# A change to a kernel

A Trainium2 kernel in raw Bass. Each change is traced through the code before it is run; then its result is given, and at the end why.

## The inputs

From the reference program:

~~~python
kernel_name = 'mk_conv_preact_d4_conv_nchw1024_r4_d78267'
~~~

The reference program's inputs, by name, type and shape:

~~~text
x: float32 [8, 256, 32, 32]
L0_conv_in_proj_w: float32 [768, 256]
L0_conv_in_proj_b: float32 [768]
L0_conv_dw_w: float32 [256, 1, 3]
L0_conv_dw_b: float32 [256]
L0_conv_dbc_w: float32 [34, 256]
L0_conv_dbc_b: float32 [34]
L0_conv_A_log: float32 [2, 8]
L0_conv_Dparam: float32 [2]
L0_conv_mobius: float32 [2, 4]
L0_conv_out_proj_w: float32 [256, 256]
L0_conv_out_proj_b: float32 [256]
L1_conv_gate_w: float32 [8, 256]
L1_conv_w1: float32 [8, 256, 256]
L1_conv_w2: float32 [8, 256, 256]
L1_conv_w3: float32 [8, 256, 256]
L2_conv_ow1: float32 [512, 256, 3, 3]
L2_conv_ob1: float32 [512]
L2_conv_w1: float32 [64, 256, 1, 1]
L2_conv_g1: float32 [64]
L2_conv_b1: float32 [64]
L2_conv_m1: float32 [64]
L2_conv_v1: float32 [64]
L2_conv_ow2: float32 [128, 64, 3, 3]
L2_conv_ob2: float32 [128]
L2_conv_w2: float32 [64, 64, 3, 3]
L2_conv_g2: float32 [64]
L2_conv_b2: float32 [64]
L2_conv_m2: float32 [64]
L2_conv_v2: float32 [64]
L2_conv_ow3: float32 [128, 64, 3, 3]
L2_conv_ob3: float32 [128]
L2_conv_w3: float32 [256, 64, 1, 1]
L2_conv_g3: float32 [256]
L2_conv_b3: float32 [256]
L2_conv_m3: float32 [256]
L2_conv_v3: float32 [256]
L3_conv_weights: float32 [256, 64]
~~~

## The kernel

This version passes the check below. Parts that the changes do not touch are left out, as marked.

~~~python
from contextlib import ExitStack
import concourse.bass as bass
from concourse import mybir
F32 = mybir.dt.float32
BF16 = mybir.dt.bfloat16
F32R = mybir.dt.float32r
ALU = mybir.AluOpType
ACT = mybir.ActivationFunctionType
AX = mybir.AxisListType.X
P = 128
B = 8
C = 256
KC = C // P
SIDE = 32
N = SIDE * SIDE
NT = N // P
HALF = 512
NH = N // HALF
PAD = SIDE + 2
HEADS = 2
S = 8
ROWS = 3 * S
DBC = 1 + 2 * S
E = 8
CM = 64
BLK = 32
NG = BLK // 4
# ... lines 28 to 33 stand in the diff
class Stage:
    def __init__(self, nc, ctx, tag):
        self.nc, self.ctx, self.tag, self.sems = nc, ctx, tag, {}
    def sb(self, name, shape, dt=F32):
        return self.ctx.enter_context(self.nc.sbuf_tensor(f"{self.tag}_{name}", shape, dt))
    def sem(self, name):
        if name not in self.sems:
            self.sems[name] = self.ctx.enter_context(self.nc.semaphore(f"{self.tag}_{name}"))
        return self.sems[name]
    def clear(self):
        for s in self.sems.values():
            self.nc.gpsimd.sem_clear(s)
        self.nc.all_engine_barrier()
class Chain:
    def __init__(self, eng, sem):
        self.eng, self.sem, self.n = eng, sem, 0
    def __call__(self, ins):
# ... lines 51 to 57 stand in the diff
        link(ins)
# ... lines 59 to 81 stand in the diff
                            ALU.pow).then_inc(st.sem("rstd"), 1)
def normalise(nc, out, x, moments, k):
    return nc.vector.tensor_scalar(out, x, moments[:, k, 3:4], moments[:, k, 7:8], ALU.subtract, ALU.mult)
def split_vector(nc, link, parts, full, rest):
    link(nc.vector.tensor_copy(parts[0], full))
    link(nc.vector.tensor_tensor(rest, full, parts[0], ALU.subtract))
    link(nc.vector.tensor_copy(parts[1], rest))
    return nc.vector.tensor_tensor(parts[2], rest, parts[1], ALU.subtract)
def image(ap, b):
    return ap[bass.ds(b, 1), :, :].rearrange("a (k p) n -> (a p) k n", p=P)
def build_scan_layer(nc, t, ps, xcur):
    with ExitStack() as ctx:
        st = Stage(nc, ctx, "l0")
        sem = st.sem
        sel = st.sb("sel", [3 * ROWS, ROWS, P], BF16)
        forward = st.sb("forward", [P, HEADS, NT, N], BF16)
        backward = st.sb("backward", [P, HEADS, NT, N], BF16)
        average = st.sb("average", [P, P])
        ident = st.sb("ident", [P, P])
        minus_half = st.sb("minus_half", [P, 4])
        in_w = st.sb("in_w", [P, KC, 3 * C])
        out_w = st.sb("out_w", [P, KC, C])
# ... lines 104 to 111 left out
        with ExitStack() as own:
            so = Stage(nc, own, "order")
# ... lines 114 to 126 left out
            loaded, chain = so.sem("loaded"), so.sem("chain")
            loads = [
# ... lines 129 to 147 left out
            with nc.Block() as block:
                n_loads = len(loads) + len(cols) + len(rest)
                @block.sync
                def _(sp):
                    for dst, src in loads:
                        sp.dma_start(dst[:, 0:src.shape[-1]], src).then_inc(loaded, 16)
                    for dst, name in cols:
                        sp.dma_start(dst[:, N:N + NT], t[name]).then_inc(loaded, 16)
                    for dst, src in rest:
                        sp.dma_start(dst, src).then_inc(loaded, 16)
                    sp.wait_ge(loaded, 16 * n_loads)
                @block.scalar
                def _(act):
                    act.wait_ge(loaded, 16 * n_loads)
                    nc.scalar.activation(decay[:, :, :], decay[:, :, :], ACT.Exp).then_inc(so.sem("decay_exp"), 1)
                @block.gpsimd
                def _(pool):
                    nc.gpsimd.memset(minus_half[:, :], -0.5).then_inc(so.sem("const"), 1)
                    nc.gpsimd.memset(ones[:, :], 1.0).then_inc(so.sem("const"), 1)
                    nc.gpsimd.memset(sc[:, :, 5], 0.5).then_inc(so.sem("const"), 1)
                    pool.wait_ge(so.sem("const"), 3)
                    pool.wait_ge(so.sem("det"), 1)
                    nc.gpsimd.tensor_tensor(sc[:, :, 4], sc[:, :, 4], sc[:, :, 5], ALU.pow).then_inc(so.sem("root"), 1)
                @block.vector
                def _(dve):
                    link = Chain(dve, chain)
                    tt, ts, stt = nc.vector.tensor_tensor, nc.vector.tensor_scalar, nc.vector.scalar_tensor_tensor
                    dve.wait_ge(so.sem("const"), 3)
                    dve.wait_ge(loaded, 16 * n_loads)
# ... lines 177 to 232 left out
                def _(pe):
                    pe.wait_ge(so.sem("const"), 3)
                    for h in range(HEADS):
                        pe.wait_ge(so.sem("diag_ready"), h + 1)
                        for c_ in range(NT):
                            ins = nc.tensor.matmul(ps[:, c_ * P:(c_ + 1) * P], ones[:, :], diag[:, c_, :],
                                                   start=True, stop=True)
                        ins.then_inc(so.sem("ranks_used"), 1)
            so.clear()
        x = st.sb("x", [P, KC, N])
        xn = st.sb("xn", [P, KC, N])
        stats = st.sb("stats", [P, KC, 6 * NH])
        moments = st.sb("moments", [P, KC, 8])
# ... lines 246 to 262 left out
        with nc.Fori(0, B) as b:
            with nc.Block() as block:
                @block.sync
                def _(sp):
                    sp.dma_start(x[:, :, :], image(t["x"], b)).then_inc(sem("x_loaded"), 16)
                    sp.wait_ge(sem("new_x"), KC)
                    sp.dma_start(image(xcur, b), x[:, :, :]).then_inc(sem("stored"), 16)
                    sp.wait_ge(sem("stored"), 16)
# ... lines 271 to 285 left out
                def _(act):
                    link = Chain(act, sem("act_chain"))
                    parts = [ssm[:, 0, 1:N + 1], ssm[:, 1, 1:N + 1], res[:, 0, :], res[:, 1, :], gate[:, 0, :], gate[:, 1, :]]
# ... lines 289 to 325 left out
                def _(dve):
                    link = Chain(dve, sem("dve_chain"))
                    tt, ts, stt = nc.vector.tensor_tensor, nc.vector.tensor_scalar, nc.vector.scalar_tensor_tensor
                    dve.wait_ge(sem("x_loaded"), 16)
                    norm_stats_vector(nc, dve, st, link, x, stats, moments, ps[:, 7 * HALF:8 * HALF])
                    for k in range(KC):
                        normalise(nc, xn[:, k, :], x[:, k, :], moments, k).then_inc(sem("xn_ready"), 1)
# ... lines 333 to 372 left out
                    for i in range(HEADS * S):
# ... lines 374 to 380 left out
                        nc.vector.tensor_tensor_scan(states[:, i % 2, :], ps[:, 0:2 * HALF], dbx[:, i % 2, :], 0.0,
                                                     ALU.mult, ALU.add).then_inc(sem("da_used"), 1)
# ... lines 383 to 389 left out
                    for h in range(HEADS):
                        stt(acc[:, h, :], xp[:, h, :], skip[:, h:h + 1], acc[:, h, :], ALU.mult,
                            ALU.add).then_inc(sem("y_ready"), 1)
# ... lines 393 to 398 left out
                    for h in range(HEADS):
# ... lines 400 to 403 left out
                        tt(xn[:, h, :], xn[:, h, :], res[:, h, :], ALU.add).then_inc(sem("mixed"), 1)
                    for m in range(KC):
                        dve.wait_ge(sem("out_ready"), m + 1)
                        tt(x[:, m, :], x[:, m, :], xf[:, m, :], ALU.add).then_inc(sem("new_x"), 1)
                @block.tensor
                def _(pe):
                    norm_stats_tensor(nc, pe, st, moments, average, ps[:, 7 * HALF:8 * HALF])
                    pe.wait_ge(sem("xn_ready"), KC)
# ... lines 412 to 445 left out
                    for h in range(HEADS):
                        pe.wait_ge(sem("xt3_ready"), h + 1)
                        for j in range(NH):
                            if h:
                                pe.wait_ge(sem("xp_ready"), j + 1)
                            else:
                                pe.wait_ge(sem("rows_p_ready"), NH + j + 1)
# ... lines 453 to 459 left out
                    for i in range(HEADS * S):
                        h, s = divmod(i, S)
                        for q, bank, ready, used in ((S + s, 2, "db_spread", "db_used"), (s, 0, "da_spread", "da_used"),
# ... lines 463 to 465 left out
                            for j in range(NH):
                                lo = (bank + j) * HALF
                                ins = nc.tensor.matmul(ps[:, lo:lo + HALF], sel[:, q, :],
# ... lines 469 to 471 left out
                    for h in range(HEADS):
                        pe.wait_ge(sem("y_ready"), h + 1)
                        for c_ in range(NT):
                            lo = h * N + c_ * P
                            ins = nc.tensor.transpose(ps[:, lo:lo + P], acc[:, h, c_ * P:(c_ + 1) * P], ident[:, :])
                        ins.then_inc(sem("y_turned"), 1)
                    for h in range(HEADS):
                        pe.wait_ge(sem("yt3_ready"), h + 1)
                        for j in range(NH):
                            lo = (4 + 2 * h + j) * HALF
                            for c_ in range(NT):
                                for i in range(3):
                                    ins = nc.tensor.matmul(ps[:, lo:lo + HALF], xt3[:, h, i, c_ * P:(c_ + 1) * P],
                                                           backward[:, h, c_, j * HALF:(j + 1) * HALF],
                                                           start=(c_ == 0 and i == 0), stop=(c_ == NT - 1 and i == 2))
                        ins.then_inc(sem("y_moved"), 1)
                    pe.wait_ge(sem("mixed"), HEADS)
                    for m in range(KC):
                        for j in range(NH):
                            for k in range(KC):
                                lo = m * N + j * HALF
                                ins = nc.tensor.matmul(ps[:, lo:lo + HALF], out_w[:, k, m * P:(m + 1) * P],
# ... lines 494 to 514 stand in the diff
        left = st.sb("left", [P, NT, E])
        work = st.sb("work", [P, NT, E])
        first = st.sb("first", [P, NT, E])
        best = st.sb("best", [P, NT, 6])
# ... lines 519 to 668 stand in the diff
        self.pos = st.sb("pos", [parts, N])
        self.parts2 = st.sb("parts2", [parts, 2, 2, N], F32R)
    def vector(self, nc, link, i, off, bias, grid):
        stt, ts = nc.vector.scalar_tensor_tensor, nc.vector.tensor_scalar
        high, low = (self.parts2[:, i % 2, j, :] for j in range(2))
        link(stt(self.pos[:, :], off, bias, grid, ALU.add, ALU.add))
        link(ts(self.pos[:, :], self.pos[:, :], 0.0, float(SIDE - 1), ALU.max, ALU.min))
        link(nc.vector.tensor_copy(high, self.pos[:, :]))
        return nc.vector.tensor_tensor(low, self.pos[:, :], high.bitcast(F32), ALU.subtract)
    def stored(self, q, i):
        return self.parts2[q * BLK:(q + 1) * BLK, i % 2, :, :].bitcast(F32)
def padded_rows(pad, j, tap):
# ... lines 681 to 690 stand in the diff
        sem = st.sem
        ow = st.sb("ow", [P, 2, KC, 9, 2, C], F32R)
        ob = st.sb("ob", [P, 2 * KC])
        grid = st.sb("grid", [P, 2, N])
        average = st.sb("average", [P, P])
        minus_half = st.sb("minus_half", [P, 4])
        pad = st.sb("pad", [P, IMGS, 2, KC, PAD, PAD], F32R)
        with ExitStack() as own:
            staged = own.enter_context(nc.sbuf_tensor("ow_staged", [P, KC, 9, 2, C], F32))
            ow_src = t["ow1"].rearrange("(k p) a y c -> p k a y c", p=P)
            loads = [
                (staged[:, 0], ow_src[:, 0]), (staged[:, 1], ow_src[:, 1]), (ob[:, :], t["ob1"]),
                (grid[:, 0, :], t["row_of"].partition_broadcast(P)), (grid[:, 1, :], t["col_of"].partition_broadcast(P)),
                (average[:, :], t["average"]),
            ]
            with nc.Block() as block:
                @block.sync
                def _(sp):
                    for dst, src in loads:
                        sp.dma_start(dst, src).then_inc(sem("loaded"), 16)
                @block.vector
                def _(dve):
                    link = Chain(dve, sem("dve_chain"))
                    dve.wait_ge(sem("loaded"), 16 * len(loads))
                    link(split_pair(nc, link, ow[:, 0], ow[:, 1], staged[:, :, :, :, :]))
                @block.gpsimd
                def _(pool):
                    nc.gpsimd.memset(minus_half[:, :], -0.5).then_inc(sem("const"), 1)
                    nc.gpsimd.memset(pad[:, :, :, :, :, :].bitcast(F32), 0.0).then_inc(sem("const"), 1)
                    pool.wait_ge(sem("const"), 2)
            st.clear()
        x = st.sb("x", [P, IMGS, KC, N])
        stats = st.sb("stats", [P, KC, 6 * NH])
        moments = st.sb("moments", [P, KC, 8])
        co = Coordinates(st, P)
        kinds = [(m, k, y) for m in range(IMGS) for k in range(KC) for y in range(2)]
        with nc.Fori(0, B // IMGS) as turn:
            b0 = turn * IMGS
            with nc.Block() as block:
                @block.sync
                def _(sp):
                    for m in range(IMGS):
                        sp.dma_start(x[:, m], image(xcur, b0 + m)).then_inc(sem(f"x_loaded{m}"), 16)
                    for m in range(IMGS):
                        sp.wait_ge(sem("xn_ready"), KC * (m + 1))
                        sp.dma_start(dense[bass.ds((b0 + m) * C, C), :].rearrange("(k p) n -> p k n", p=P),
                                     x[:, m]).then_inc(sem("stored"), 16)
                    for i, (m, k, y) in enumerate(kinds):
                        sp.wait_ge(sem("coords_ready"), i + 1)
                        for q in range(P // BLK):
                            blk = (b0 + m) * (C // BLK) + k * (P // BLK) + q
                            sp.dma_start(coords[bass.ds(blk, 1), y, :, :, :].rearrange("a s p n -> (a p) s n"),
                                         co.stored(q, i)).then_inc(sem(f"coords_stored{i}"), 16)
                    for i in range(len(kinds)):
                        sp.wait_ge(sem(f"coords_stored{i}"), 16 * (P // BLK))
                    sp.wait_ge(sem("stored"), 16 * IMGS)
                @block.gpsimd
                def _(pool):
                    for m in range(IMGS):
                        norm_stats_pool(nc, pool, st, moments, minus_half, m)
                @block.vector
                def _(dve):
                    link = Chain(dve, sem("dve_chain"))
                    for m in range(IMGS):
                        dve.wait_ge(sem(f"x_loaded{m}"), 16)
                        norm_stats_vector(nc, dve, st, link, x[:, m], stats, moments, ps[:, 7 * HALF:8 * HALF], m)
                        for k in range(KC):
                            normalise(nc, x[:, m, k, :], x[:, m, k, :], moments, k).then_inc(sem("xn_ready"), 1)
                            dve.wait_ge(sem("xn_ready"), m * KC + k + 1)
                            inner = [pad[:, m, i, k, 1:SIDE + 1, 1:SIDE + 1] for i in range(2)]
                            split_pair(nc, link, inner[0], inner[1], x[:, m, k, :].rearrange("p (y w) -> p y w", w=SIDE))\
                                .then_inc(sem("split_ready"), 1)
# ... lines 763 to 772 left out
                def _(pe):
                    for i, (m, k, y) in enumerate(kinds):
                        if i < IMGS:
                            norm_stats_tensor(nc, pe, st, moments, average, ps[:, 7 * HALF:8 * HALF], i)
                        if k == 0 and y == 0:
                            pe.wait_ge(sem("split_ready"), KC * (m + 1))
# ... lines 779 to 790 left out
def build_gather(nc, t, ps, dense, coords, gathered, blocks, tag):
    with ExitStack() as ctx:
        st = Stage(nc, ctx, tag)
        sem = st.sem
        spread_f = st.sb("spread_f", [P, 2, NG, P])
        spread = st.sb("spread", [P, 2, NG, P], F32R)
        fold = st.sb("fold", [P, NG, BLK])
        index = st.sb("index", [P, 1])
# ... lines 799 to 804 left out
        loads = [(spread_f[:, :, :, :], t["sel_spread"]), (fold[:, :, :], t["sel_fold"]), (index[:, :], t["minus_index"])]
        with nc.Block() as block:
            @block.sync
            def _(sp):
                for dst, src in loads:
                    sp.dma_start(dst, src).then_inc(sem("loaded"), 16)
            @block.vector
            def _(dve):
                dve.wait_ge(sem("loaded"), 16 * len(loads))
                nc.vector.tensor_copy(spread[:, :, :, :], spread_f[:, :, :, :]).then_inc(sem("spread_const"), 1)
                dve.wait_ge(sem("spread_const"), 1)
            @block.gpsimd
            def _(pool):
                nc.gpsimd.memset(img[:, :, :, :], 0.0).then_inc(sem("const"), 1)
                pool.wait_ge(sem("const"), 1)
        st.clear()
        steps = [(s, j, g, u) for s in range(SETS) for j in range(NH) for g in range(NG) for u in range(UNITS)]
        n = len(steps)
        per = NG * UNITS
        with nc.Fori(0, blocks // (SETS * UNITS)) as turn:
            n0 = turn * (SETS * UNITS)
            with nc.Block() as block:
                @block.sync
                def _(sp):
                    for s in range(SETS):
                        sp.dma_start(coord[:, s, :, :].bitcast(F32), coords[bass.ds(n0 + s * UNITS, UNITS), :, :, :, :]
                                     .rearrange("a y s p n -> (y s p) a n")).then_inc(sem(f"coord_loaded{s}"), 16)
                        src = dense[bass.ds((n0 + s * UNITS) * BLK, UNITS * BLK), :]\
# ... lines 833 to 941 left out
def build_middle(nc, t, ps, gathered, dense, coords, n):
    with ExitStack() as ctx:
        st = Stage(nc, ctx, f"o{n}")
        sem = st.sem
# ... lines 946 to 951 left out
        minus_half = st.sb("minus_half", [P, 1])
# ... lines 953 to 955 left out
        loads = [
# ... lines 957 to 963 left out
            def _(sp):
                for dst, src in loads:
                    sp.dma_start(dst, src).then_inc(sem("loaded"), 16)
            @block.gpsimd
            def _(pool):
                nc.gpsimd.memset(minus_half[:, :], -0.5).then_inc(sem("const"), 1)
                nc.gpsimd.memset(stack[:, :, :, :], 0.0).then_inc(sem("const"), 1)
                if n == 3:
                    nc.gpsimd.memset(x[:, :, :, :], 0.0).then_inc(sem("const"), 1)
                pool.wait_ge(sem("const"), n)
                pool.wait_ge(sem("bn_var"), 1)
                nc.gpsimd.tensor_tensor(bn[:, 3:4], bn[:, 2:3], minus_half[:, :], ALU.pow).then_inc(sem("bn_root"), 1)
            @block.vector
            def _(dve):
                dve.wait_ge(sem("loaded"), 16 * len(loads))
                link = Chain(dve, sem("dve_chain"))
                batch_norm_setup(nc, dve, link, sem, cols[:, :].unsqueeze(2), bn[:, :].unsqueeze(2), minus_half)
        st.clear()
        rows = HALF // SIDE
        with nc.Fori(0, B // PASS) as turn:
            b0 = turn * PASS
            with nc.Block() as block:
                @block.sync
                def _(sp):
                    for m in range(PASS):
# ... lines 989 to 992 left out
                        else:
                            src = gathered[bass.ds(b * CM, CM), :].rearrange("p (y w) -> p y w", w=SIDE)
# ... lines 995 to 1001 left out
                                     stack[0:CM, m, 1:SIDE + 1, 1:SIDE + 1]).then_inc(sem("stored"), 16)
# ... lines 1003 to 1009 left out
                    sp.wait_ge(sem("stored"), 16 * PASS)
                @block.scalar
                def _(act):
                    for m in range(PASS):
                        act.wait_ge(sem("conv_ready"), m + 1)
                        lo = (m % 2) * HALF
                        for j in range(NH):
                            for r in range(2):
                                part = slice(j * CM, (j + 1) * CM)
# ... lines 1019 to 1025 left out
                    link = Chain(dve, sem("dve_chain"))
# ... lines 1027 to 1062 left out
def build_last(nc, t, ps, xcur, gathered, out):
    with ExitStack() as ctx:
        st = Stage(nc, ctx, "l3")
        sem = st.sem
        w3 = st.sb("w3", [CM, C])
# ... lines 1068 to 1070 left out
        average = st.sb("average", [P, P])
        minus_half = st.sb("minus_half", [P, 4])
        x = st.sb("x", [P, KC, N])
        xn = st.sb("xn", [P, KC, N])
        stats = st.sb("stats", [P, KC, 6 * NH])
        moments = st.sb("moments", [P, KC, 8])
        h = st.sb("h", [CM, N])
        r = st.sb("r", [P, KC, N])
        loads = [
# ... lines 1080 to 1084 left out
            def _(sp):
                for dst, src in loads:
                    sp.dma_start(dst, src).then_inc(sem("loaded"), 16)
                sp.wait_ge(sem("loaded"), 16 * len(loads))
            @block.gpsimd
            def _(pool):
                nc.gpsimd.memset(minus_half[:, :], -0.5).then_inc(sem("const"), 1)
                pool.wait_ge(sem("const"), 1)
                pool.wait_ge(sem("bn_var"), 1)
                nc.gpsimd.tensor_tensor(bn[:, 3], bn[:, 2], minus_half[:, 0:KC], ALU.pow).then_inc(sem("bn_root"), 1)
            @block.vector
            def _(dve):
                dve.wait_ge(sem("loaded"), 16 * len(loads))
                link = Chain(dve, sem("dve_chain"))
                batch_norm_setup(nc, dve, link, sem, cols, bn, minus_half)
# ... lines 1100 to 1103 left out
                def _(sp):
                    sp.dma_start(h[:, :], gathered[bass.ds(b * CM, CM), :]).then_inc(sem("h_loaded"), 16)
                    sp.dma_start(x[:, :, :], image(xcur, b)).then_inc(sem("x_loaded"), 16)
                    sp.wait_ge(sem("new_x"), KC)
                    sp.dma_start(image(out, b), x[:, :, :]).then_inc(sem("stored"), 16)
                    sp.wait_ge(sem("stored"), 16)
                @block.gpsimd
                def _(pool):
                    norm_stats_pool(nc, pool, st, moments, minus_half)
                @block.scalar
                def _(act):
                    for m in range(KC):
                        act.wait_ge(sem("wide_ready"), m + 1)
                        nc.scalar.activation(r[:, m, :], ps[:, m * N:(m + 1) * N], ACT.Relu, bias=bn[:, 1, m:m + 1],
                                             scale=bn[:, 0, m:m + 1]).then_inc(sem("relu_ready"), 1)
                @block.vector
                def _(dve):
                    link = Chain(dve, sem("dve_chain"))
                    tt = nc.vector.tensor_tensor
                    dve.wait_ge(sem("x_loaded"), 16)
# ... lines 1124 to 1128 left out
                        normalise(nc, xn[:, k, :], x[:, k, :], moments, k).then_inc(sem("xn_ready"), 1)
                    for m in range(KC):
                        dve.wait_ge(sem("last_ready"), m + 1)
                        tt(x[:, m, :], ps[:, m * N:(m + 1) * N], x[:, m, :], ALU.add).then_inc(sem("new_x"), 1)
# ... lines 1133 to 1142 left out
                    pe.wait_ge(sem("xn_ready"), KC)
# ... lines 1144 to 1151 left out
LAYERS = "0123"
def kernel_program(nc, t, out):
    with ExitStack() as ctx:
        def dram(name, shape, dt=F32):
            return nc.dram_tensor(name, shape, dt, kind="Internal").ap()
        ps = ctx.enter_context(nc.psum_tensor("ps", [P, 8 * HALF], F32))
# ... lines 1158 to 1165 left out
        src = t["x"] if LAYERS == "23" else xcur
# ... lines 1167 to 1176 left out
def constants():
# ... lines 1178 to 1188 left out
    sel_experts = np.zeros((3 * E, E, P), np.float32)
    for e in range(E):
        sel_experts[e::E, e, :] = 1
    spread = np.zeros((P, 2, NG, P), np.float32)
# ... lines 1193 to 1257 left out
~~~

## The check

Each version is built for the chip and then run in the instruction-level simulator with its race detector on. The run must end, and the outputs must be finite and agree with the reference within bounds. A version can fail by a data race, a semaphore race, a deadlock, NaN or inf, wrong values, a read of memory that it has not written, or a refusal by the build. The simulator fills memory that was never written with NaN and refuses most reads of bytes that still belong to an earlier tile.

## Change 1, to the kernel above

~~~diff
--- before.py
+++ after.py
@@ -28,6 +28,7 @@
 UNITS = P // BLK
 SETS = 2
 IMGS = 2
+EXPERT_IMGS = 4
 PASS = 4
 GN_EPS = 1e-5
 BN_EPS = 1e-5
@@ -51,7 +52,7 @@
         self.n += 1
         ins.then_inc(self.sem, 1)
         self.eng.wait_ge(self.sem, self.n)
-def norm_stats_vector(nc, dve, st, link, x, stats, moments, psum, m=0):
+def norm_begin(nc, st, link, x, stats, moments):
     for k in range(KC):
         for h in range(NH):
             ins = nc.vector.bn_stats(stats[:, k, 6 * h:6 * h + 6], x[:, k, h * HALF:(h + 1) * HALF])
@@ -59,23 +60,33 @@
     for k in range(KC):
         link(nc.vector.bn_aggr(moments[:, k, 0:2], stats[:, k, :]))
     nc.vector.tensor_copy(moments[:, 0:KC, 2], moments[:, 0:KC, 0]).then_inc(st.sem("means_ready"), 1)
+def norm_spread(nc, dve, st, link, moments, psum, m=0):
     dve.wait_ge(st.sem("group_means"), m + 1)
     link(nc.vector.tensor_copy(moments[:, 0:KC, 3], psum[:, 0:KC]))
     link(nc.vector.tensor_tensor(moments[:, 0:KC, 4], moments[:, 0:KC, 0], moments[:, 0:KC, 3], ALU.subtract))
     link(nc.vector.tensor_tensor(moments[:, 0:KC, 4], moments[:, 0:KC, 4], moments[:, 0:KC, 4], ALU.mult))
     nc.vector.tensor_tensor(moments[:, 0:KC, 5], moments[:, 0:KC, 4], moments[:, 0:KC, 1],
                             ALU.add).then_inc(st.sem("spread_ready"), 1)
+def norm_end(nc, dve, st, moments, psum, m=0):
     dve.wait_ge(st.sem("group_vars"), m + 1)
     nc.vector.tensor_scalar(moments[:, 0:KC, 6], psum[:, 8:8 + KC], GN_EPS, None,
                             ALU.add).then_inc(st.sem("var_eps"), 1)
     dve.wait_ge(st.sem("rstd"), m + 1)
-def norm_stats_tensor(nc, pe, st, moments, average, psum, m=0):
+def norm_stats_vector(nc, dve, st, link, x, stats, moments, psum, m=0):
+    norm_begin(nc, st, link, x, stats, moments)
+    norm_spread(nc, dve, st, link, moments, psum, m)
+    norm_end(nc, dve, st, moments, psum, m)
+def norm_means_tensor(nc, pe, st, moments, average, psum, m=0):
     pe.wait_ge(st.sem("means_ready"), m + 1)
     nc.tensor.matmul(psum[:, 0:KC], average[:, :], moments[:, 0:KC, 2], start=True,
                      stop=True).then_inc(st.sem("group_means"), 1)
+def norm_vars_tensor(nc, pe, st, moments, average, psum, m=0):
     pe.wait_ge(st.sem("spread_ready"), m + 1)
     nc.tensor.matmul(psum[:, 8:8 + KC], average[:, :], moments[:, 0:KC, 5], start=True,
                      stop=True).then_inc(st.sem("group_vars"), 1)
+def norm_stats_tensor(nc, pe, st, moments, average, psum, m=0):
+    norm_means_tensor(nc, pe, st, moments, average, psum, m)
+    norm_vars_tensor(nc, pe, st, moments, average, psum, m)
 def norm_stats_pool(nc, pool, st, moments, minus_half, m=0):
     pool.wait_ge(st.sem("var_eps"), m + 1)
     nc.gpsimd.tensor_tensor(moments[:, 0:KC, 7], moments[:, 0:KC, 6], minus_half[:, 0:KC],
@@ -494,21 +505,55 @@
                                                        xn[:, k, j * HALF:(j + 1) * HALF], start=(k == 0), stop=(k == KC - 1))
                         ins.then_inc(sem("out_projected"), 1)
             st.clear()
+def split_pair(nc, link, high, low, full):
+    link(nc.vector.tensor_copy(high, full))
+    return nc.vector.tensor_tensor(low, full, high.bitcast(F32), ALU.subtract)
+PRODUCTS = ((0, 0), (0, 1), (1, 0))
 def build_expert_layer(nc, t, ps, src, dst):
     with ExitStack() as ctx:
         st = Stage(nc, ctx, "l1")
         sem = st.sem
-        w1 = st.sb("w1", [P, KC, E, C])
-        w3 = st.sb("w3", [P, KC, E, C])
-        w2 = st.sb("w2", [P, KC, E, C])
+        w1, w3, w2 = (st.sb(n, [P, 2, KC, E, C], F32R) for n in ("w1", "w3", "w2"))
         gate_w = st.sb("gate_w", [P, KC, E])
         sel = st.sb("sel", [3 * E, E, P], BF16)
         average = st.sb("average", [P, P])
         ident = st.sb("ident", [P, P], BF16)
         minus_half = st.sb("minus_half", [P, 4])
         index = st.sb("index", [P, E])
-        x = st.sb("x", [P, KC, N])
+        with ExitStack() as own:
+            staged = own.enter_context(nc.sbuf_tensor("w_staged", [P, 2, KC, E, C], F32))
+            loads = [
+                (gate_w[:, :, :], t["gate_w"].rearrange("(k p) e -> p k e", p=P)),
+                (sel[:, :, :], t["sel_experts"].bitcast(BF16)), (average[:, :], t["average"]),
+                (ident[:, :], t["ident_bf16"].bitcast(BF16)), (index[:, :], t["index"].partition_broadcast(P)),
+            ]
+            weights = ((w1, "w1"), (w3, "w3"), (w2, "w2"))
+            with nc.Block() as block:
+                @block.sync
+                def _(sp):
+                    for i, (_, name) in enumerate(weights):
+                        if i >= 2:
+                            sp.wait_ge(sem("weights_split"), i - 1)
+                        sp.dma_start(staged[:, i % 2], t[name].rearrange("(k p) e f -> p k e f", p=P))\
+                          .then_inc(sem(f"staged{i}"), 16)
+                    for to, of in loads:
+                        sp.dma_start(to, of).then_inc(sem("loaded"), 16)
+                    sp.wait_ge(sem("loaded"), 16 * len(loads))
+                @block.vector
+                def _(dve):
+                    link = Chain(dve, sem("dve_chain"))
+                    for i, (w, _) in enumerate(weights):
+                        dve.wait_ge(sem(f"staged{i}"), 16)
+                        split_pair(nc, link, w[:, 0], w[:, 1], staged[:, i % 2]).then_inc(sem("weights_split"), 1)
+                    dve.wait_ge(sem("weights_split"), 3)
+                @block.gpsimd
+                def _(pool):
+                    nc.gpsimd.memset(minus_half[:, :], -0.5).then_inc(sem("const"), 1)
+                    pool.wait_ge(sem("const"), 1)
+            st.clear()
+        x = st.sb("x", [P, 2, KC, N])
         xn = st.sb("xn", [P, KC, N])
+        pair = st.sb("pair", [P, 2, 2, KC, N], F32R)
         stats = st.sb("stats", [P, KC, 6 * NH])
         moments = st.sb("moments", [P, KC, 8])
         prob = st.sb("prob", [P, NT, E])
@@ -519,150 +564,198 @@
         comb = st.sb("comb", [P, NT, E])
         comb_rest = st.sb("comb_rest", [P, NT, E])
         comb3 = st.sb("comb3", [P, NT, 3, E], BF16)
-        comb_t = st.sb("comb_t", [3 * E, N], BF16)
+        comb_t = st.sb("comb_t", [3 * E, 2, N], BF16)
+        weight = st.sb("weight", [P, 2, HALF])
         act1 = st.sb("act1", [P, 2, HALF])
-        hid = st.sb("hid", [P, 2, HALF])
-        mixed = st.sb("mixed", [P, 2, HALF])
-        loads = [
-            (w1[:, :, :, :], t["w1"].rearrange("(k p) e f -> p k e f", p=P)),
-            (w3[:, :, :, :], t["w3"].rearrange("(k p) e f -> p k e f", p=P)),
-            (w2[:, :, :, :], t["w2"].rearrange("(k p) e f -> p k e f", p=P)),
-            (gate_w[:, :, :], t["gate_w"].rearrange("(k p) e -> p k e", p=P)),
-            (sel[:, :, :], t["sel_experts"].bitcast(BF16)), (average[:, :], t["average"]), (ident[:, :], t["ident_bf16"].bitcast(BF16)),
-            (index[:, :], t["index"].partition_broadcast(P)),
-        ]
-        with nc.Block() as block:
-            @block.sync
-            def _(sp):
-                for to, of in loads:
-                    sp.dma_start(to, of).then_inc(sem("loaded"), 16)
-                sp.wait_ge(sem("loaded"), 16 * len(loads))
-            @block.gpsimd
-            def _(pool):
-                nc.gpsimd.memset(minus_half[:, :], -0.5).then_inc(sem("const"), 1)
-                pool.wait_ge(sem("const"), 1)
-        st.clear()
-        steps = [(j, e, f) for j in range(NH) for e in range(E) for f in range(KC)]
-        with nc.Fori(0, B) as b:
+        mixed = st.sb("mixed", [P, HALF])
+        mixed2 = st.sb("mixed2", [P, 3, 2, HALF], F32R)
+        steps = [(m, j, e, f) for m in range(EXPERT_IMGS) for j in range(NH) for e in range(E) for f in range(KC)]
+        per = NH * E * KC
+        bank = lambda i: ps[:, i * HALF:(i + 1) * HALF]
+        small = bank(7)
+        AT = {"begin": 1, "means": 3, "spread": 4, "vars": 5, "end": 6, "logits": 8, "shift": 9, "exp": 10, "choose": 11,
+              "turn0": 14, "copy0": 15, "turn1": 16, "copy1": 17}
+        def parts_at(i, parts):
+            m, k = divmod(i, per)
+            out = [(p, 0) for p in parts] if i == 0 else []
+            if m + 1 < EXPERT_IMGS:
+                out += [(p, m + 1) for p in parts if AT[p] == k]
+            return out
+        with nc.Fori(0, B // EXPERT_IMGS) as turn:
+            b0 = turn * EXPERT_IMGS
             with nc.Block() as block:
                 @block.sync
                 def _(sp):
-                    sp.dma_start(x[:, :, :], image(src, b)).then_inc(sem("x_loaded"), 16)
-                    sp.wait_ge(sem("new_x"), NH * KC)
-                    sp.dma_start(image(dst, b), x[:, :, :]).then_inc(sem("stored"), 16)
-                    sp.wait_ge(sem("stored"), 16)
+                    for m in range(EXPERT_IMGS + 1):
+                        if m < EXPERT_IMGS:
+                            if m >= 2:
+                                sp.wait_ge(sem(f"stored{m - 2}"), 16)
+                            sp.dma_start(x[:, m % 2], image(src, b0 + m)).then_inc(sem(f"x_loaded{m}"), 16)
+                        if m:
+                            sp.wait_ge(sem("new_x"), NH * KC * m)
+                            sp.dma_start(image(dst, b0 + m - 1), x[:, (m - 1) % 2]).then_inc(sem(f"stored{m - 1}"), 16)
+                    for m in range(max(0, EXPERT_IMGS - 2), EXPERT_IMGS):
+                        sp.wait_ge(sem(f"stored{m}"), 16)
                 @block.gpsimd
                 def _(pool):
-                    norm_stats_pool(nc, pool, st, moments, minus_half)
+                    for m in range(EXPERT_IMGS):
+                        norm_stats_pool(nc, pool, st, moments, minus_half, m)
                 @block.scalar
                 def _(act):
-                    act.wait_ge(sem("shifted"), 1)
-                    nc.scalar.activation(prob[:, :, :], prob[:, :, :], ACT.Exp).then_inc(sem("exped"), 1)
-                    act.wait_ge(sem("comb_turned"), 1)
-                    nc.scalar.activation(comb_t[:, :], ps[0:3 * E, 0:N], ACT.Copy).then_inc(sem("comb_t_ready"), 1)
-                    for i, (j, e, f) in enumerate(steps):
+                    def router(part, m):
+                        if part == "exp":
+                            act.wait_ge(sem("shifted"), m + 1)
+                            nc.scalar.activation(prob[:, :, :], prob[:, :, :], ACT.Exp).then_inc(sem("exped"), 1)
+                        else:
+                            h = int(part[-1])
+                            act.wait_ge(sem("comb_turned"), 2 * m + h + 1)
+                            nc.scalar.activation(comb_t[:, m % 2, h * HALF:(h + 1) * HALF], small[0:3 * E, :],
+                                                 ACT.Copy).then_inc(sem("comb_t_ready"), 1)
+                    for i, (m, j, e, f) in enumerate(steps):
+                        for p in parts_at(i, ("exp", "copy0", "copy1")):
+                            router(*p)
+                        if f == 0:
+                            act.wait_ge(sem("weight_spread"), i // KC + 1)
+                            if i >= 2 * KC:
+                                act.wait_ge(sem("mixed_ready"), i - KC)
+                            nc.scalar.activation(weight[:, (i // KC) % 2, :], bank(4), ACT.Copy).then_inc(sem("weight_ready"), 1)
                         act.wait_ge(sem("up_ready"), i + 1)
                         if i >= 2:
-                            act.wait_ge(sem("hid_ready"), i - 1)
-                        nc.scalar.activation(act1[:, i % 2, :], ps[:, (i % 2) * HALF:(i % 2 + 1) * HALF],
-                                             ACT.Gelu).then_inc(sem("gelu_ready"), 1)
+                            act.wait_ge(sem("mixed_ready"), i - 1)
+                        nc.scalar.activation(act1[:, i % 2, :], bank(i % 2), ACT.Gelu).then_inc(sem("gelu_ready"), 1)
                 @block.vector
                 def _(dve):
                     link = Chain(dve, sem("dve_chain"))
                     tt, ts, stt = nc.vector.tensor_tensor, nc.vector.tensor_scalar, nc.vector.scalar_tensor_tensor
                     def spread(v):
                         return v.unsqueeze(2).to_broadcast([P, NT, E])
-                    dve.wait_ge(sem("x_loaded"), 16)
-                    norm_stats_vector(nc, dve, st, link, x, stats, moments, ps[:, 7 * HALF:8 * HALF])
-                    for k in range(KC):
-                        normalise(nc, xn[:, k, :], x[:, k, :], moments, k).then_inc(sem("xn_ready"), 1)
-                    dve.wait_ge(sem("logits_ready"), 1)
-                    logits = ps[:, 6 * HALF:6 * HALF + NT * E].rearrange("p (t e) -> p t e", t=NT)
-                    link(nc.vector.tensor_reduce(best[:, :, 0], logits, AX, ALU.max))
-                    tt(prob[:, :, :], logits, spread(best[:, :, 0]), ALU.subtract).then_inc(sem("shifted"), 1)
-                    dve.wait_ge(sem("exped"), 1)
-                    link(nc.vector.tensor_reduce(best[:, :, 1], prob[:, :, :], AX, ALU.add))
-                    link(nc.vector.reciprocal(best[:, :, 1], best[:, :, 1]))
-                    link(tt(prob[:, :, :], prob[:, :, :], spread(best[:, :, 1]), ALU.mult))
-                    link(nc.vector.tensor_copy(left[:, :, :], prob[:, :, :]))
-                    link(nc.vector.memset(comb[:, :, :], 0.0))
-                    idx = index[:, :].unsqueeze(1).to_broadcast([P, NT, E])
-                    for r in range(2):
-                        link(nc.vector.tensor_reduce(best[:, :, 2 + r], left[:, :, :], AX, ALU.max))
-                        link(tt(work[:, :, :], left[:, :, :], spread(best[:, :, 2 + r]), ALU.not_equal))
-                        link(stt(work[:, :, :], work[:, :, :], float(E), idx, ALU.mult, ALU.add))
-                        link(nc.vector.tensor_reduce(best[:, :, 4], work[:, :, :], AX, ALU.min))
-                        link(tt(first[:, :, :], idx, spread(best[:, :, 4]), ALU.is_equal))
-                        link(stt(left[:, :, :], first[:, :, :], -2.0, left[:, :, :], ALU.mult, ALU.add))
-                        link(tt(first[:, :, :], first[:, :, :], prob[:, :, :], ALU.mult))
-                        link(tt(comb[:, :, :], comb[:, :, :], first[:, :, :], ALU.add))
-                    link(tt(best[:, :, 5], best[:, :, 2], best[:, :, 3], ALU.add))
-                    link(nc.vector.reciprocal(best[:, :, 5], best[:, :, 5]))
-                    link(tt(comb[:, :, :], comb[:, :, :], spread(best[:, :, 5]), ALU.mult))
-                    split_vector(nc, link, [comb3[:, :, i, :] for i in range(3)], comb[:, :, :],
-                                 comb_rest[:, :, :]).then_inc(sem("comb3_ready"), 1)
-                    for i, (j, e, f) in enumerate(steps):
+                    def choose(m):
+                        dve.wait_ge(sem("exped"), m + 1)
+                        link(nc.vector.tensor_reduce(best[:, :, 1], prob[:, :, :], AX, ALU.add))
+                        link(nc.vector.reciprocal(best[:, :, 1], best[:, :, 1]))
+                        link(tt(prob[:, :, :], prob[:, :, :], spread(best[:, :, 1]), ALU.mult))
+                        link(nc.vector.tensor_copy(left[:, :, :], prob[:, :, :]))
+                        link(nc.vector.memset(comb[:, :, :], 0.0))
+                        idx = index[:, :].unsqueeze(1).to_broadcast([P, NT, E])
+                        for r in range(2):
+                            link(nc.vector.tensor_reduce(best[:, :, 2 + r], left[:, :, :], AX, ALU.max))
+                            link(tt(work[:, :, :], left[:, :, :], spread(best[:, :, 2 + r]), ALU.not_equal))
+                            link(stt(work[:, :, :], work[:, :, :], float(E), idx, ALU.mult, ALU.add))
+                            link(nc.vector.tensor_reduce(best[:, :, 4], work[:, :, :], AX, ALU.min))
+                            link(tt(first[:, :, :], idx, spread(best[:, :, 4]), ALU.is_equal))
+                            link(stt(left[:, :, :], first[:, :, :], -2.0, left[:, :, :], ALU.mult, ALU.add))
+                            link(tt(first[:, :, :], first[:, :, :], prob[:, :, :], ALU.mult))
+                            link(tt(comb[:, :, :], comb[:, :, :], first[:, :, :], ALU.add))
+                        link(tt(best[:, :, 5], best[:, :, 2], best[:, :, 3], ALU.add))
+                        link(nc.vector.reciprocal(best[:, :, 5], best[:, :, 5]))
+                        link(tt(comb[:, :, :], comb[:, :, :], spread(best[:, :, 5]), ALU.mult))
+                        split_vector(nc, link, [comb3[:, :, i, :] for i in range(3)], comb[:, :, :],
+                                     comb_rest[:, :, :]).then_inc(sem("comb3_ready"), 1)
+                    def router(part, m):
+                        if part == "begin":
+                            dve.wait_ge(sem(f"x_loaded{m}"), 16)
+                            norm_begin(nc, st, link, x[:, m % 2], stats, moments)
+                        elif part == "spread":
+                            norm_spread(nc, dve, st, link, moments, small, m)
+                        elif part == "end":
+                            norm_end(nc, dve, st, moments, small, m)
+                            for k in range(KC):
+                                normalise(nc, xn[:, k, :], x[:, m % 2, k, :], moments, k).then_inc(sem("xn_ready"), 1)
+                            dve.wait_ge(sem("xn_ready"), KC * (m + 1))
+                            split_pair(nc, link, pair[:, m % 2, 0], pair[:, m % 2, 1], xn[:, :, :]).then_inc(sem("pair_ready"), 1)
+                        elif part == "shift":
+                            dve.wait_ge(sem("logits_ready"), m + 1)
+                            logits = small[:, 64:64 + NT * E].rearrange("p (t e) -> p t e", t=NT)
+                            link(nc.vector.tensor_reduce(best[:, :, 0], logits, AX, ALU.max))
+                            tt(prob[:, :, :], logits, spread(best[:, :, 0]), ALU.subtract).then_inc(sem("shifted"), 1)
+                        else:
+                            choose(m)
+                    def new_x(k):
+                        m, j, _, _ = steps[k]
+                        dve.wait_ge(sem("down_done"), k + 1)
+                        for c in range(KC):
+                            part = x[:, m % 2, c, j * HALF:(j + 1) * HALF]
+                            nc.vector.tensor_tensor(part, bank(5 + c), part, ALU.add).then_inc(sem("new_x"), 1)
+                    for i, (m, j, e, f) in enumerate(steps):
+                        for p in parts_at(i, ("begin", "spread", "end", "shift", "choose")):
+                            router(*p)
                         dve.wait_ge(sem("gelu_ready"), i + 1)
-                        link(tt(hid[:, i % 2, :], ps[:, (2 + i % 2) * HALF:(3 + i % 2) * HALF], act1[:, i % 2, :], ALU.mult))
-                        ins = nc.vector.memset(best[:, 0, 0:1], 0.0)
-                        ins.then_inc(sem("hid_ready"), 1)
-                        dve.wait_ge(sem("weight_spread"), i // KC + 1)
-                        if i >= 2:
-                            dve.wait_ge(sem("down_done"), i - 1)
-                        tt(mixed[:, i % 2, :], ps[:, 4 * HALF:5 * HALF], hid[:, i % 2, :],
-                           ALU.mult).then_inc(sem("mixed_ready"), 1)
-                        if i % (E * KC) == E * KC - 1:
-                            dve.wait_ge(sem("down_done"), i + 1)
-                            for m in range(KC):
-                                tt(x[:, m, j * HALF:(j + 1) * HALF], ps[:, (5 + m) * HALF:(6 + m) * HALF],
-                                   x[:, m, j * HALF:(j + 1) * HALF], ALU.add).then_inc(sem("new_x"), 1)
+                        link(tt(act1[:, i % 2, :], bank(2 + i % 2), act1[:, i % 2, :], ALU.mult))
+                        dve.wait_ge(sem("weight_ready"), i // KC + 1)
+                        tt(mixed[:, :], act1[:, i % 2, :], weight[:, (i // KC) % 2, :], ALU.mult).then_inc(sem("mixed_ready"), 1)
+                        dve.wait_ge(sem("mixed_ready"), i + 1)
+                        if i >= 3:
+                            dve.wait_ge(sem("down_done"), i - 2)
+                        split_pair(nc, link, mixed2[:, i % 3, 0, :], mixed2[:, i % 3, 1, :], mixed[:, :])\
+                            .then_inc(sem("split_ready"), 1)
+                        dve.wait_ge(sem("split_ready"), i + 1)
+                        k = i - 3
+                        if k >= 0 and (k + 1) % (E * KC) == 0:
+                            new_x(k)
+                    new_x(len(steps) - 1)
                 @block.tensor
                 def _(pe):
-                    norm_stats_tensor(nc, pe, st, moments, average, ps[:, 7 * HALF:8 * HALF])
-                    pe.wait_ge(sem("xn_ready"), KC)
-                    for c_ in range(NT):
-                        for k in range(KC):
-                            lo = 6 * HALF + c_ * E
-                            ins = nc.tensor.matmul(ps[:, lo:lo + E], xn[:, k, c_ * P:(c_ + 1) * P], gate_w[:, k, :],
-                                                   start=(k == 0), stop=(k == KC - 1))
-                    ins.then_inc(sem("logits_ready"), 1)
-                    pe.wait_ge(sem("comb3_ready"), 1)
-                    for c_ in range(NT):
-                        ins = nc.tensor.matmul(ps[0:3 * E, c_ * P:(c_ + 1) * P],
-                                               comb3[:, c_, :, :].rearrange("p a e -> p (a e)"), ident[:, :],
-                                               start=True, stop=True)
-                    ins.then_inc(sem("comb_turned"), 1)
-                    pe.wait_ge(sem("comb_t_ready"), 1)
+                    def router(part, m):
+                        if part == "means":
+                            norm_means_tensor(nc, pe, st, moments, average, small, m)
+                        elif part == "vars":
+                            norm_vars_tensor(nc, pe, st, moments, average, small, m)
+                        elif part == "logits":
+                            pe.wait_ge(sem("xn_ready"), KC * (m + 1))
+                            for c_ in range(NT):
+                                for k in range(KC):
+                                    lo = 64 + c_ * E
+                                    ins = nc.tensor.matmul(small[:, lo:lo + E], xn[:, k, c_ * P:(c_ + 1) * P],
+                                                           gate_w[:, k, :], start=(k == 0), stop=(k == KC - 1))
+                            ins.then_inc(sem("logits_ready"), 1)
+                        else:
+                            h = int(part[-1])
+                            pe.wait_ge(sem("comb3_ready"), m + 1)
+                            if h:
+                                pe.wait_ge(sem("comb_t_ready"), 2 * m + 1)
+                            for c_ in range(NT // 2):
+                                ins = nc.tensor.matmul(small[0:3 * E, c_ * P:(c_ + 1) * P],
+                                                       comb3[:, h * NT // 2 + c_, :, :].rearrange("p a e -> p (a e)"),
+                                                       ident[:, :], start=True, stop=True)
+                            ins.then_inc(sem("comb_turned"), 1)
                     def up(i):
-                        j, e, f = steps[i]
+                        m, j, e, f = steps[i]
+                        if i % per == 0:
+                            pe.wait_ge(sem("pair_ready"), m + 1)
+                        if f == 0:
+                            pe.wait_ge(sem("comb_t_ready"), 2 * m + 2)
+                            if i:
+                                pe.wait_ge(sem("weight_ready"), i // KC)
+                            nc.tensor.matmul(bank(4), sel[:, e, :], comb_t[:, m % 2, j * HALF:(j + 1) * HALF],
+                                             start=True, stop=True).then_inc(sem("weight_spread"), 1)
                         if i >= 2:
-                            pe.wait_ge(sem("hid_ready"), i - 1)
-                        for bank, w in ((0, w1), (2, w3)):
-                            lo = (bank + i % 2) * HALF
+                            pe.wait_ge(sem("mixed_ready"), i - 1)
+                        for b_, w in ((0, w1), (2, w3)):
                             for k in range(KC):
-                                ins = nc.tensor.matmul(ps[:, lo:lo + HALF], w[:, k, e, f * P:(f + 1) * P],
-                                                       xn[:, k, j * HALF:(j + 1) * HALF], start=(k == 0), stop=(k == KC - 1))
+                                for r, (a, c) in enumerate(PRODUCTS):
+                                    ins = nc.tensor.matmul(bank(b_ + i % 2), w[:, a, k, e, f * P:(f + 1) * P],
+                                                           pair[:, m % 2, c, k, j * HALF:(j + 1) * HALF],
+                                                           start=(k == 0 and r == 0), stop=(k == KC - 1 and r == 2))
                         ins.then_inc(sem("up_ready"), 1)
                     def down(i):
-                        j, e, f = steps[i]
-                        if f == 0:
-                            if i:
-                                pe.wait_ge(sem("mixed_ready"), i)
-                            nc.tensor.matmul(ps[:, 4 * HALF:5 * HALF], sel[:, e, :], comb_t[:, j * HALF:(j + 1) * HALF],
-                                             start=True, stop=True).then_inc(sem("weight_spread"), 1)
-                        pe.wait_ge(sem("mixed_ready"), i + 1)
-                        if e == 0 and f == 0 and j:
-                            pe.wait_ge(sem("new_x"), KC * j)
-                        for m in range(KC):
-                            lo = (5 + m) * HALF
-                            ins = nc.tensor.matmul(ps[:, lo:lo + HALF], w2[:, f, e, m * P:(m + 1) * P], mixed[:, i % 2, :],
-                                                   start=(e == 0 and f == 0), stop=(e == E - 1 and f == KC - 1))
+                        m, j, e, f = steps[i]
+                        pe.wait_ge(sem("split_ready"), i + 1)
+                        if e == 0 and f == 0 and i:
+                            pe.wait_ge(sem("new_x"), KC * (i // (E * KC)))
+                        for c in range(KC):
+                            for r, (a, d) in enumerate(PRODUCTS):
+                                ins = nc.tensor.matmul(bank(5 + c), w2[:, a, f, e, c * P:(c + 1) * P], mixed2[:, i % 3, d, :],
+                                                       start=(e == 0 and f == 0 and r == 0),
+                                                       stop=(e == E - 1 and f == KC - 1 and r == 2))
                         ins.then_inc(sem("down_done"), 1)
-                    up(0)
                     for i in range(len(steps)):
-                        if i + 1 < len(steps):
-                            up(i + 1)
-                        down(i)
+                        for p in parts_at(i, ("means", "vars", "logits", "turn0", "turn1")):
+                            router(*p)
+                        up(i)
+                        if i >= 2:
+                            down(i - 2)
+                    down(len(steps) - 2)
+                    down(len(steps) - 1)
             st.clear()
 class Coordinates:
     def __init__(self, st, parts):
@@ -681,10 +774,6 @@
     dy, dx = divmod(tap, 3)
     rows = HALF // SIDE
     return pad[:, j * rows + dy:j * rows + dy + rows, dx:dx + SIDE]
-def split_pair(nc, link, high, low, full):
-    link(nc.vector.tensor_copy(high, full))
-    return nc.vector.tensor_tensor(low, full, high.bitcast(F32), ALU.subtract)
-PRODUCTS = ((0, 0), (0, 1), (1, 0))
 def build_offsets_1(nc, t, ps, xcur, dense, coords):
     with ExitStack() as ctx:
         st = Stage(nc, ctx, "o1")
~~~

### Trace

1. The diff in order:
   - `EXPERT_IMGS = 4` is new.
   - The norm helpers are cut into begin/spread/end on the vector engine and means/vars on the tensor engine. The old names are kept as wrappers.
   - `split_pair` and `PRODUCTS` move up.
   - The expert layer's `w1`, `w3`, `w2` become F32R `[P,2,KC,E,C]`, filled through a two-slot `w_staged` with semaphores `staged0..2` and `weights_split`.
   - `x` gains two slots. New buffers are `pair` (2 slots), `weight` (2), `mixed` (1) and `mixed2` (3); `comb_t` gets 2 slots.
   - Loop: two turns of four images, with `steps` over (m,j,e,f) and router parts placed by `AT`. Banks 0/1 hold w1 products, 2/3 w3 products, 4 the spread weight, 5/6 the down sums, 7 (`small`) the router.
   - SP loads and stores per image, with `x_loaded{m}` and `stored{m}`.

2. Constants. KC=2, NH=2, E=8, so `per` = 2·8·2 = 32, `len(steps)` = 128 and `E * KC` = 16. `B // EXPERT_IMGS` = 2 turns.

3. Space. The weights take 3·32768 = 98304 bytes. `x` 16384, `xn` 8192, `pair` 32768, `weight` 4096, `act1` 4096, `mixed` 2048, `mixed2` 12288, `comb_t` 4096, `sel` 2048, plus a few KiB of small tiles. That is about 188 000 bytes against roughly 208 KiB usable (the Trainium skill, SBUF page). During setup `w_staged` adds 32768 to the 98304, and it is released before `x` is made. The space holds.

4. Setup. Can w2's load overwrite slot 0 early? SP runs `sp.wait_ge(sem("weights_split"), i - 1)` with i=2, so it waits for 1, reached when the low-half subtract for w1 finishes. Inside `split_pair` the copy is linked before the subtract. The DVE ends on `weights_split` 3, and `st.clear()` follows the block. Nothing is left open.

5. First trip, i=0. `parts_at(0, ...)` gives every part for image 0.
   - PE: means, vars, logits, turn0, turn1, then `up(0)`, which waits `pair_ready` 1 and `comb_t_ready` 2.
   - DVE: begin, spread, end, shift, choose. ACT: exp, copy0, copy1.
   - Each wait has its increment earlier in the other stream. turn1 overwrites the columns turn0 used only after `comb_t_ready` 1, so bank 7 is not read and written at once.

6. Inner pipeline at a middle trip, i=10.
   - `up(10)` waits `mixed_ready` 9, meaning steps 0 to 8 have consumed banks 0 and 2.
   - ACT rewrites `act1[0]` after the same count. `weight` slot 1 is rewritten after `mixed_ready` 8, and steps 6 and 7, its last readers, are included.
   - `mixed` is rewritten after `split_ready` 10. `mixed2[:, 1]` was read by down(7), and `dve.wait_ge(sem("down_done"), i - 2)` waits for 8, which counts it.
   - `down(8)` is issued after `up(10)` and waits `split_ready` 9. No cycle appears here.

7. The first half's sums, k=15. `new_x(15)` runs when `k = i - 3` gives 15, at DVE step 18, needing `down_done` 16, from down(15) at PE step 17. `down(16)` at PE step 18 waits `new_x` 2, and `up(18)` has already been issued, so DVE step 18 is not starved. This one moves.

8. Router parts for image 1 (m=0).
   - begin at step 1 needs `x_loaded1`. SP issues loads 0 and 1 before any `new_x` wait, so this is satisfied.
   - means at PE 3, spread at DVE 4, vars at PE 5, end at DVE 6, logits at PE 8, shift at DVE 9, exp at ACT 10, choose at DVE 11, turn0 at PE 14, copy0 at ACT 15, turn1 at PE 16, copy1 at ACT 17. Each consumer comes later than its producer.
   - `pair[:, 1]` is new for image 1, so image 0's reads in slot 0 are untouched.

9. Router parts for image 2. `AT["begin"]` = 1 and `m + 1` = 2 gives m=1, hence i = 32+1 = 33. There `dve.wait_ge(sem(f"x_loaded{m}"), 16)` waits on `x_loaded2`. Which SP work precedes that load?
   - SP pass m=1: load image 1, then `sp.wait_ge(sem("new_x"), NH * KC * m)`, i.e. 4, then store image 0 with `stored0`.
   - SP pass m=2: `sp.wait_ge(sem(f"stored{m - 2}"), 16)`, i.e. `stored0`, then load image 2 into `x[:, 0]`.
   - So `x_loaded2` needs `new_x` ≥ 4.

10. When does `new_x` reach 4? `new_x(15)` at DVE step 18 makes it 2. The next call satisfies `(k + 1) % 16 == 0` with k=31, at i = 34, after step 34's router parts and split. The trailing `new_x(len(steps) - 1)` is later still. At the router of step 33 the count is therefore exactly 2.

11. Can anything else raise `new_x` or `x_loaded2`? `new_x` is incremented only inside the DVE's `new_x(k)`, and the DVE stream is stopped at step 33 before it. `x_loaded2` comes only from SP's load, and SP is stopped at `new_x` 4. The cycle is DVE step 33 → `x_loaded2` → `stored0` → `new_x` 4 → DVE step 34. DVE program order closes it, independent of timing.

12. Do the other engines merely follow? PE can issue `up(33)` and `up(34)`, then waits at `down(32)` for `new_x` 4, or earlier at the image-2 means if those come due. ACT runs out of `up_ready` or `mixed_ready`. Pool waits `var_eps` 3. None of them breaks the cycle.

13. Remaining places. `pair[:, 0]` would be rewritten for image 2 at DVE step 38, after `gelu_ready` 38 shows image 0's ups complete, so it would be ordered. `xn` is rewritten after `logits_ready` of the image before it. `new_x` adds bank 5 or 6 with an SBUF half, so only one input is from PSUM, which the Trainium skill's PSUM page allows.

14. Weighing. No race, illegal operand or space shortage shows in the printed lines before DVE step 33. The wait there cannot be met on any schedule in the first turn, since the image-0 sums are completed one step after image 2's begin. The forecast is a deadlock, with the DVE and SP each waiting on the other.

Verdict before the run: it deadlocks (chance of passing: 3 in 100).

### Result

The version deadlocked.

~~~text
DeadlockException: Deadlock detected!
simulate(): machine quiescent with 50 timeline(s) still parked — deadlock:
  core 0 I-1535: parked on SemWait { wait: SyncWait { sync_type: semaphore, id: 163, ant_name: Some("l1_new_x"), wait_mode: sem_ge_imm, wait_value: Some(4), wait_reg: None }, receive_overhead_ns: 0 }
  core 0 I-1567: parked on SemWait { wait: SyncWait { sync_type: semaphore, id: 170, ant_name: Some("l1_var_eps"), wait_mode: sem_ge_imm, wait_value: Some(3), wait_reg: None }, receive_overhead_ns: 35 }
  core 0 I-1740: parked on SemWait { wait: SyncWait { sync_type: semaphore, id: 178, ant_name: Some("l1_up_ready"), wait_mode: sem_ge_imm, wait_value: Some(36), wait_reg: None }, receive_overhead_ns: 4 }
  core 0 I-2712: parked on SemWait { wait: SyncWait { sync_type: semaphore, id: 165, ant_name: Some("l1_x_loaded2"), wait_mode: sem_ge_imm, wait_value: Some(16), wait_reg: None }, receive_overhead_ns: 7 }
[cut]
~~~

## Trying a fix

Steps 9 to 11 hold. `l1_new_x` at 4 is SP's wait and `l1_x_loaded2` at 16 the vector engine's. The fault is `"begin": 1`: begin must fall at part-step 3 or later. Moving all of `AT` by two keeps the spacing. The message is cut.

~~~diff
--- before.py
+++ after.py
@@ -574,6 +574,6 @@
         bank = lambda i: ps[:, i * HALF:(i + 1) * HALF]
         small = bank(7)
-        AT = {"begin": 1, "means": 3, "spread": 4, "vars": 5, "end": 6, "logits": 8, "shift": 9, "exp": 10, "choose": 11,
-              "turn0": 14, "copy0": 15, "turn1": 16, "copy1": 17}
+        AT = {"begin": 3, "means": 5, "spread": 6, "vars": 7, "end": 8, "logits": 10, "shift": 11, "exp": 12, "choose": 13,
+              "turn0": 16, "copy0": 17, "turn1": 18, "copy1": 19}
         def parts_at(i, parts):
             m, k = divmod(i, per)
~~~

Image 2 now begins at step 35, after `new_x(31)` at step 34 has raised the count to 4; image 3 begins at step 67, after 8 at step 66. Both loads can then finish. `turn1` now meets `down(16)` at PE step 18, but waits only on earlier work, and `copy1` at 19 stays below 32. Space and counts are unchanged. The remaining risk is a fault past step 33 that the deadlock hid. Chance of passing: 88 in 100.

The patched version passed the check.

The pass confirms that the wait on `x_loaded2`, moved to step 35 behind `new_x(31)`, can be met, and that nothing later stops or fails the check; it was not run on a chip. The patch cures the fault and keeps the two `x` slots and the interleaved router. That `begin` alone would do at 3 was not tested.

## Why change 1 failed

A wait cannot be met when the increment that it needs is placed later in the same in-order stream, or depends, through another engine, on one that is; the rule comes from the code. Before the change each trip of the loop took one image: SP issued its load first, and the vector engine waited for it before anything else, so no load waited for `new_x` of work behind that wait. A chip would hang too (not run); the Trainium skill's page on debugging hangs lists unsatisfiable semaphore waits as a cause.

The trace in hindsight. The forecast was right, and by the real cause. Steps 9 to 11 decided it, and they hold.

Step 12 is false in "or earlier at the image-2 means": those fall at PE step 35, after `down(32)` at step 34, which needs `split_ready` 33, already reached, and then stops on `new_x` 4. Step 1 is false in listing `mixed` as a new buffer: it stood there before with two slots, and the change cuts it to one; no later step rests on that.

The result settles step 12's open choice for ACT: it is parked on `up_ready`, not `mixed_ready`. Recounted, these numbers hold: 98304 weight bytes, `mixed_ready` 9 for `up(10)`, `down_done` 8 for `mixed2[:, 1]`. The pass of the patched version agrees with step 13, which expected no further fault in the reuse of `pair` and `xn`.

To carry over. When a change prefetches work for a later image into an earlier image's steps of an in-order stream, count the step at which the buffer slot's last release is issued in that same stream, including pipeline lag such as `k = i - 3`, and check that the wait stands after it.
